# A change to a kernel

A Trainium2 kernel in raw Bass. Each change is traced through the code before it is run; then its result is given, and at the end why.

## The inputs

From the reference program:

~~~python
kernel_name = 'mk_prb_d1_jaxref_r8_a0e742'
~~~

The reference program's inputs, by name, type and shape:

~~~text
L0_attn_X: float32 [8, 256, 128]
L0_attn_W_q: float32 [128, 128]
L0_attn_W_k: float32 [128, 128]
L0_attn_W_v: float32 [128, 128]
L0_attn_b_q: float32 [128]
L0_attn_b_k: float32 [128]
L0_attn_b_v: float32 [128]
L0_ffn_Wqkv: float32 [6, 128, 3072]
L0_ffn_q_scale: float32 [6, 64]
L0_ffn_k_scale: float32 [6, 64]
L0_ffn_Wo: float32 [6, 1024, 128]
L0_ffn_ln_g: float32 [6, 128]
L0_ffn_ln_b: float32 [6, 128]
L0_ffn_W1: float32 [6, 128, 682]
L0_ffn_b1: float32 [6, 682]
L0_ffn_W2: float32 [6, 341, 128]
L0_ffn_b2: float32 [6, 128]
~~~

## The kernel

This version passes the check below. Parts that the changes do not touch are left out, as marked.

~~~python
from contextlib import ExitStack
import concourse.bass as bass
import numpy as np
from concourse import mybir
F32 = mybir.dt.float32
F32R = mybir.dt.float32r
BF16 = mybir.dt.bfloat16
ALU = mybir.AluOpType
ACT = mybir.ActivationFunctionType
AX = mybir.AxisListType
P = 128
SEQS, LEN = 8, 256
TILES = LEN // P
DEPTH, HEADS, DH, WIN = 6, 16, 64, 32
INNER = HEADS * DH
HD = DH // 2
PAIRS = HEADS // 2
HID = int(P * 4 * 2 / 3)
HCH = 3
HLAST = HID - 2 * P
STEPS = DEPTH * SEQS
CH = 512
CHH = CH // DH
QKV = 3 * INNER
WLOADS = 6
WCH = QKV // CH
WPARTS = WCH + 1
MASKED = -1.0e30
DEEP = 6
BLOCK = 256
SPLIT_FROM = 1
PARTS = ((0, 1), (1, 3), (3, SEQS))
QK_BANK, T_BANK = (7, 6, 3, 5, 4, 2, 1, 3), (0, 0, 5, 4, 7, 6, 7, 0)
V_BANK, P_BANK, O_BANK = (2, 5, 1, 0), (7, 1, 7, 1), (5, 6, 4, 4)
S_BANK, W_BANK, H_BANK = ((2, 3), (3, 2)), (4, 6), (0, 5, 6)
XIN_BANK, N_BANK, D_BANK = 6, 4, 1
LAST_N2, LAST_SC = (3, 7), (3, 7)
AHEAD = (0, 1, 2,)
LAST, TAIL = STEPS - 1, STEPS + 2
LAST_D = (D_BANK, 2)
EPS = 1e-5
def nth(per, n, e):
    return max(0, n * per + e)
def upto(per, n, i):
    return max(0, n * (per // 2) + i // 2 + 1)
def done(n):
    return max(0, n + 1)
def live(n):
    return 0 <= n < STEPS
def program(nc, X, Wq, Wk, Wv, bq, bk, bv, Wqkv, q_scale, k_scale, Wo, ln_g, ln_b, W1, b1, W2, b2,
            rot_base, masks, ident_f, out):
    ctx = ExitStack()
    with ctx:
        def sb(name, cols, dt=F32):
            return ctx.enter_context(nc.sbuf_tensor(name, [P, cols], dt))
        def sem(name):
            return ctx.enter_context(nc.semaphore(name))
        def sems(name, k):
            return [sem(f"{name}{i}") for i in range(k)]
# ... lines 60 to 69 left out
        w_2 = sb("w_2", 2 * HCH * P)
        b_1 = sb("b_1", 2 * HCH * DEPTH)
        gain = sb("gain", DEPTH)
        shift = sb("shift", DEPTH)
        rtab = sb("rtab", DEPTH * 4 * TILES * DH)
        xin = sb("xin", 2 * TILES * P)
        xs = sb("xs", 2 * TILES * P)
        x_hi = sb("x_hi", 2 * LEN, F32R)
        x_lo = sb("x_lo", 2 * LEN, F32R)
        sq = sb("sq", 2 * CH)
        parts = sb("parts", 2 * 2 * CH)
        rot = sb("rot", TILES * 4 * CH)
        n2 = sb("n2", TILES * 2 * HEADS)
        n2c = sb("n2c", TILES * 2 * HEADS)
        logs = sb("logs", TILES * 2 * HEADS)
        root = sb("root", TILES * 2 * HEADS)
        half_sq = sb("half_sq", TILES * 2 * HEADS)
        newton = sb("newton", TILES * 2 * HEADS)
        rnorm = sb("rnorm", TILES * 2 * HEADS)
        tiny = sb("tiny", 2)
        minus_half = sb("minus_half", HEADS)
        eps = sb("eps", TILES)
        qt = sb("qt", PAIRS * LEN)
        kt = sb("kt", PAIRS * (WIN + LEN))
        v = sb("v", TILES * INNER)
        vb = sb("vb", TILES * INNER)
        es = sb("es", 2 * CH)
        m8 = sb("m8", 2 * PAIRS)
        s8 = sb("s8", 2 * PAIRS)
        r8 = sb("r8", 2 * PAIRS)
        pz = sb("pz", 2 * PAIRS * P)
        ot = sb("ot", PAIRS * LEN)
        stat = sb("stat", TILES * 6)
        mv = sb("mv", TILES * 2)
        ve = sb("ve", TILES)
        rstd = sb("rstd", TILES)
        xn = sb("xn", TILES * P)
        xg_hi = sb("xg_hi", LEN, F32R)
        xg_lo = sb("xg_lo", LEN, F32R)
        gt = sb("gt", HCH * LEN)
        ht = sb("ht", HCH * LEN)
        place = 0
        def early(cols):
            nonlocal place
            place += cols
            return rot[:, place - cols:place]
        aw = early(3 * P)
        abv = early(P)
        ax = early(LEN)
        aq = early(LEN)
        ak = early(LEN)
        av = early(2 * LEN)
        aprob = early(TILES * LEN)
        apt = early(TILES * LEN)
        scales = early(2 * DEPTH * DH)
        rbase = gt[:, 0:4 * TILES * DH]
        abq = sb("abq", 2)
        st0 = sb("st0", SEQS * TILES * 6)
        mv0 = sb("mv0", SEQS * TILES * 2)
        ve0 = sb("ve0", SEQS * TILES)
        rs0 = sb("rs0", SEQS * TILES)
        am2 = sb("am2", TILES)
        as2 = sb("as2", TILES)
        ar2 = sb("ar2", TILES)
        bank = [ctx.enter_context(nc.psum_tensor(f"bank{i}", [P, CH], F32)) for i in range(8)]
        pF = bank[XIN_BANK]
        pQ = (bank[7], bank[3])
        pT, pS, pP, pO = (bank[i] for i in (0, 1, 2, 4))
        s_first = sem("s_first")
        s_table = sem("s_table")
        s_late = sem("s_late")
        s_x = sems("s_part", len(PARTS))
        s_wq = sems("s_wq", WPARTS)
        s_wh = sem("s_wh")
        s_wl = sem("s_wl")
        s_w = sem("s_w")
        s_zero = sem("s_zero")
        s_whole = sem("s_whole")
        s_xready = sem("s_xready")
        s_xin = sems("s_xin", 2)
        s_xt = sem("s_xt")
        s_xh = sem("s_xh")
        s_xl = sem("s_xl")
        s_qk = sems("s_qk", 8)
        s_vp = sems("s_vp", 4)
        s_sq = sems("s_sq", 2)
        s_rot = sems("s_rot", 2)
        s_n2 = sems("s_n2", 2)
        s_add = sems("s_add", 2)
        s_n2c = sems("s_n2c", TILES)
        s_log = sems("s_log", TILES)
        s_root = sems("s_root", TILES)
# ... lines 162 to 199 left out
        s_a = {k: sem("s_a_" + k) for k in ("t", "x", "qkv", "q", "k", "v", "s", "max", "neg", "exp",
                                            "rec", "pt", "pte", "o", "done")}
        s_ahead = sem("s_ahead")
        s_out = sem("s_out")
        def layer(n):
            return n // SEQS
        def par(n):
            return (n // SEQS) % 2
        def tokens(t, n, T, k=1):
            o = (n % SEQS) * (TILES * P) + T * P
            return t[:, o:o + k * P]
        def buffer(t, n, w):
            return t[:, (n % 2) * w:(n % 2 + 1) * w]
        def width(j):
            return P if j < HCH - 1 else HLAST
        def chunk(l, c):
            if c < WCH:
                return slice((c % 2) * CH, (c % 2 + 1) * CH), slice((l % 2) * QKV + c * CH, (l % 2) * QKV + (c + 1) * CH)
            return slice(2 * CH, 2 * CH + 2 * HID), slice((l % 2) * 2 * HID, (l % 2 + 1) * 2 * HID)
        def heads(a):
            return a.rearrange("p (h c) -> p h c", c=DH)
        rt5 = rtab[:, :].rearrange("p (l z w t c) -> p l z w t c", l=DEPTH, z=2, w=2, t=TILES)
        def over(a, k, w):
            return a.unsqueeze(2).to_broadcast([P, k, w])
# ... lines 224 to 228 left out
        def some(s):
            return 0 <= s < SEQS
        block = ctx.enter_context(nc.Block())
        @block.sync
        def _(sp):
# ... lines 234 to 263 left out
            def qkv_weights(l, c):
                sp.wait_ge(s_wl, max(0, l * WPARTS + c - 1 if c > 1 else (l - 1) * WPARTS + c + 5))
                sp.dma_start(w_new[:, chunk(l, c)[0]], Wqkv[l * P:(l + 1) * P, c * CH:(c + 1) * CH]).then_inc(s_wq[c], 16)
            def up_weights(l):
                sp.wait_ge(s_wl, l * WPARTS)
                sp.dma_start(w_new[:, chunk(l, WCH)[0]], W1[l * P:(l + 1) * P, :]).then_inc(s_wq[WCH], 16)
# ... lines 270 to 275 left out
            for half in range(2):
                for j in range(HCH):
                    o, c = (half * HCH + j) * DEPTH, half * HID + j * P
                    sp.dma_start(b_1[0:width(j), o:o + DEPTH], b1[:, c:c + width(j)].rearrange("l c -> c l"),
                                 allow_slow_non_contiguous=True).then_inc(s_late, 16)
            for l in range(2):
                for part in range(WLOADS):
                    weights(l, part)
            def shifted(n, dst, signal, by_pool=False):
                src = tokens(x_tok, n, 0, TILES).rearrange("p (t c) -> p t c", t=TILES)
                dst = buffer(dst, n, LEN).rearrange("p (t c) -> p t c", t=TILES)
                h = P // 2
                sp.dma_start(dst[16:P, :, h:], src[15:P - 1, :, h:]).then_inc(signal, 16)
                sp.dma_start(dst[1:16, :, h:], src[0:15, :, h:]).then_inc(signal, 16)
                sp.dma_start(dst[0:1, 1, h:], src[P - 1:P, 0, h:]).then_inc(signal, 16)
                if not by_pool:
                    sp.dma_start(dst[:, :, 0:h], src[:, :, 0:h]).then_inc(signal, 16)
            def load_x(n, ahead=False):
                if (n == 0) != ahead:
                    return
                if n < SEQS:
                    sp.wait_ge(s_whole, n + 1)
                else:
                    sp.wait_ge(s_xready, n - SEQS + 1)
                sp.wait_ge(s_xt, nth(1, n, -1))
                shifted(n, xin, s_xin[n % 2])
            def load_xs(n):
                sp.wait_ge(s_mid[0], done(n))
                sp.wait_ge(s_mid[1], done(n))
                sp.wait_ge(s_xn, nth(1, n, -1))
                shifted(n, xs, s_xs[n % 2], True)
            def copy_v0(n):
                for c in range(2):
                    sp.wait_ge(s_v[c], done(n))
                sp.wait_ge(s_av[1], upto(4, n - 1, 1))
                sp.dma_start(vb[WIN:P, 0:INNER], v[0:P - WIN, 0:INNER]).then_inc(s_vb[0], 16)
            def copy_v1(n):
                for c in range(4):
                    sp.wait_ge(s_v[c], done(n))
                sp.wait_ge(s_av[1], upto(4, n - 1, 3))
                sp.dma_start(vb[0:WIN, INNER:], v[P - WIN:P, 0:INNER]).then_inc(s_vb[1], 16)
                sp.dma_start(vb[WIN:P, INNER:], v[0:P - WIN, INNER:]).then_inc(s_vb[1], 16)
            def later_weights(n):
                l, k = n // SEQS + 1, n % SEQS
                if n < SEQS or l >= DEPTH:
                    return
                if k == 0:
                    sp.wait_ge(s_xready, n)
                for part in ((0,), (1,), (2, 3), (4, 5), (), (), (), ())[k]:
                    weights(l, part)
            def later_qkv(n):
# ... lines 327 to 330 left out
                elif k and l + 2 < DEPTH:
                    if k <= WCH:
                        qkv_weights(l + 2, k - WCH + 1)
                    else:
                        up_weights(l + 2)
            sp.wait_ge(s_zero, 2)
            for c in range(2, 4):
                qkv_weights(0, c)
# ... lines 339 to 357 left out
            def store(n):
                q = n % SEQS
                if layer(n) == DEPTH - 1:
                    sp.wait_ge(s_whole, SEQS + q + 1)
                    sp.dma_start(out.rearrange("s (t p) c -> p s t c", p=P)[:, q:q + 1],
                                 tok[:, q:q + 1]).then_inc(s_out, 16)
# ... lines 364 to 368 left out
        NFIRST, NTABLE, NLATE = 7, 3, 9
        @block.gpsimd
        def _(pool):
# ... lines 372 to 377 left out
            g.memset(xin[:, :], 0.0)
            g.memset(xs[:, :], 0.0).then_inc(s_zero, 1)
            def first_powers(i):
                a, b = TILES * PARTS[i][0], TILES * PARTS[i][1]
                pool.wait_ge(s_l0, 2 * b)
                g.tensor_scalar(ve0[:, a:b].unsqueeze(2),
                                mv0[:, 2 * a:2 * b].rearrange("p (k a) -> p k a", a=2)[:, :, 1:2],
                                EPS, 1.0, ALU.add, ALU.mult).then_inc(s_l0p, 1)
                pool.wait_ge(s_l0p, 2 * i + 1)
                g.tensor_tensor(rs0[:, a:b], ve0[:, a:b], minus_half[:, 0:b - a], ALU.pow).then_inc(s_l0p, 1)
# ... lines 388 to 393 left out
            for k in range(4):
                for T in range(TILES):
                    last = g.tensor_tensor(rt[:, :, k, T, :], sc[:, k // 2],
                                           rb[:, k, T, :].unsqueeze(1).to_broadcast([P, DEPTH, DH]), ALU.mult)
            last.then_inc(s_zero, 1)
            def split_lo(l, c):
                pool.wait_ge(s_wh, l * WPARTS + c + 1)
                new, w = chunk(l, c)
                hi, lo = (w_hi, w_lo) if c < WCH else (w1_hi, w1_lo)
                g.tensor_tensor(lo[:, w], w_new[:, new], hi[:, w].bitcast(F32), ALU.subtract).then_inc(s_wl, 1)
            def next_lo(n):
                c = n % SEQS - SPLIT_FROM
                if 0 <= c < WPARTS and layer(n) < DEPTH - 1:
                    split_lo(layer(n) + 1, c)
            def add(n, i):
                pool.wait_ge(s_rot[i % 2], upto(8, n, i))
                pool.wait_ge(s_qt[i], done(n - 1))
                b = (i % 2) * 2 * CH
                halves = "p (h z c) -> p h z c"
                g.tensor_tensor(rot[:, i * CH:(i + 1) * CH].rearrange(halves, z=2, c=HD),
                                parts[:, b:b + CH].rearrange(halves, z=2, c=HD),
                                parts[:, b + CH:b + 2 * CH].rearrange(halves, z=2, c=HD)[:, :, ::-1, :], ALU.add)\
                 .then_inc(s_add[i % 2], 1)
            def scale(n, i):
                T, m = i // 4, i % 4
                pool.wait_ge(s_add[i % 2], upto(8, n, i))
                pool.wait_ge(s_rn[T], done(n))
                c = heads(rot[:, i * CH:(i + 1) * CH])
                r = rnorm[:, T * 2 * HEADS + m * CHH:T * 2 * HEADS + (m + 1) * CHH]
                g.tensor_tensor(c, c, over(r, CHH, DH), ALU.mult).then_inc(s_sc[i], 1)
            def divide(n, u):
                pool.wait_ge(s_rec[u % 2], upto(4, n, u))
                e = heads(es[:, (u % 2) * CH:(u % 2 + 1) * CH])
                g.tensor_tensor(e, e, over(r8[:, (u % 2) * PAIRS:(u % 2 + 1) * PAIRS], PAIRS, DH), ALU.mult)\
                 .then_inc(s_p[u % 2], 1)
            def deviation(n):
                pool.wait_ge(s_mv, 2 * n + 2)
                g.tensor_tensor(ve[:, :].unsqueeze(2), mv[:, :].rearrange("p (k a) -> p k a", a=2)[:, :, 1:2],
                                eps[:, :].unsqueeze(2), ALU.add).then_inc(s_ve, 1)
                pool.wait_ge(s_ve, n + 1)
                g.tensor_tensor(rstd[:, :], ve[:, :], minus_half[:, 0:TILES], ALU.pow).then_inc(s_rstd, 1)
            def normalise(n):
                pool.wait_ge(s_rstd, n + 1)
                pool.wait_ge(s_xnt, n)
                x = buffer(xs, n, LEN)
                for T in range(TILES):
                    last = g.tensor_scalar(xn[:, T * P:(T + 1) * P], x[:, T * P:(T + 1) * P], mv[:, 2 * T:2 * T + 1],
                                           rstd[:, T:T + 1], ALU.subtract, ALU.mult)
                last.then_inc(s_xn, 1)
            def lower_half(n):
                for T in range(TILES):
                    pool.wait_ge(s_mid[T], done(n))
                pool.wait_ge(s_xn, nth(1, n, -1))
                src = tokens(x_tok, n, 0, TILES).rearrange("p (t c) -> p t c", t=TILES)
                dst = buffer(xs, n, LEN).rearrange("p (t c) -> p t c", t=TILES)
                g.tensor_scalar(dst[:, :, 0:P // 2], src[:, :, 0:P // 2], 0.0, 1.0, ALU.add, ALU.mult)\
                 .then_inc(s_xs[n % 2], 16)
            for c in range(WPARTS):
                split_lo(0, c)
            def iteration(n):
# ... lines 454 to 472 left out
                if live(n - 1):
                    scale(n - 1, 1)
                    scale(n - 1, 0)
                    scale(n - 1, 2)
                    add(n - 1, 6)
                if live(n - 4):
                    normalise(n - 4)
                if live(n - 2):
                    divide(n - 2, 2)
                if live(n - 1):
                    scale(n - 1, 3)
                    add(n - 1, 7)
                if live(n - 2):
                    divide(n - 2, 3)
                if live(n - 3):
                    lower_half(n - 3)
                if live(n):
                    add(n, 0)
                    add(n, 1)
            for n in range(TAIL + 1):
                iteration(n)
            deviation(LAST)
        @block.scalar
        def _(act):
            a = nc.scalar
            for dst, src in ((aw[:, 0:P], Wq), (aw[:, P:2 * P], Wk), (aw[:, 2 * P:3 * P], Wv),
                             (abq[:, 0:1], bq.rearrange("(p a) -> p a", a=1)),
                             (abq[:, 1:2], bk.rearrange("(p a) -> p a", a=1)),
                             (abv[:, :], bv.partition_broadcast(P))):
                act.dma_start(dst, src).then_inc(s_first, 16)
            act.wait_ge(s_first, 16 * NFIRST)
            a.activation(as2[:, :], ident[:, 0:TILES], ACT.Exp)
            def first_copy_p(s):
                act.wait_ge(s_a["pt"], nth(1, s, 1))
                act.wait_ge(s_a["o"], nth(1, s - 1, 1))
                a.activation(apt[:, :], pP[:, :], ACT.Copy).then_inc(s_a["pte"], 1)
            def first_copy_x(s):
                act.wait_ge(s_a["t"], nth(1, s, 1))
                act.wait_ge(s_a["qkv"], nth(3, s - 1, 3))
                a.activation(ax[:, :], pT[:, 0:LEN], ACT.Copy).then_inc(s_a["x"], 1)
            def first_bias(s):
                act.wait_ge(s_a["qkv"], nth(3, s, 1))
                act.wait_ge(s_a["s"], nth(1, s - 1, 1))
                a.activation(aq[:, :], pQ[0][:, 0:LEN], ACT.Identity, bias=abq[:, 0:1]).then_inc(s_a["q"], 1)
                act.wait_ge(s_a["qkv"], nth(3, s, 2))
                a.activation(ak[:, :], pQ[1][:, 0:LEN], ACT.Identity, bias=abq[:, 1:2]).then_inc(s_a["k"], 1)
            def first_exps(s):
                act.wait_ge(s_a["neg"], nth(1, s, 1))
                act.wait_ge(s_a["pt"], nth(1, s - 1, 1))
                act.wait_ge(s_a["rec"], nth(1, s - 1, 1))
                for T in range(TILES):
                    a.activation(aprob[:, T * LEN:(T + 1) * LEN], pS[:, T * LEN:(T + 1) * LEN], ACT.Exp,
                                 scale=float(P) ** -0.5, bias=am2[:, T:T + 1],
                                 accum_out=as2[:, T:T + 1]).then_inc(s_a["exp"], 1)
            def first_attention(s):
                if some(s - 1):
                    first_copy_p(s - 1)
                if some(s + 1):
                    first_copy_x(s + 1)
                if some(s):
                    first_exps(s)
                if some(s + 1):
                    first_bias(s + 1)
            def split_hi(l, c):
                act.wait_ge(s_wq[c], 16 * (l + 1))
                if l > 1:
                    last = (l - 1) * SEQS - 1
                    if c == WCH:
                        for j in range(HCH):
                            act.wait_ge(s_hid[j], done(last))
                    for k in range(2):
                        if c < 4:
                            act.wait_ge(s_qk[c + 4 * k], done(last))
                        elif c < WCH:
                            act.wait_ge(s_vp[c - 4 + 2 * k], done(last))
                new, w = chunk(l, c)
                a.activation((w_hi if c < WCH else w1_hi)[:, w], w_new[:, new], ACT.Copy).then_inc(s_wh, 1)
            def next_hi(n):
                c = n % SEQS - SPLIT_FROM
                if 0 <= c < WPARTS and layer(n) < DEPTH - 1:
                    split_hi(layer(n) + 1, c)
            def take_x(n, ahead=False):
                if (n == 0) != ahead:
                    return
                act.wait_ge(s_xt, done(n))
                act.wait_ge(s_vp[2], done(n - 2))
                a.activation(buffer(x_hi, n, LEN), bank[XIN_BANK][:, 0:LEN], ACT.Copy).then_inc(s_xh, 1)
            for s in range(-1, SEQS - 1):
                first_attention(s)
                if 0 <= s < WPARTS:
                    split_hi(0, s)
            first_copy_p(SEQS - 2)
            take_x(0, True)
            first_exps(SEQS - 1)
            first_copy_p(SEQS - 1)
            act.wait_ge(s_late, 16 * NLATE)
            act.wait_ge(s_zero, 2)
            def exp_and_log():
                a.add_instruction(mybir.InstLoadActFuncSet(name=nc.get_next_instruction_name(),
                                                           engine=mybir.EngineType.Activation, act_func_set_id=6))
            def square(n, i):
                act.wait_ge(s_qk[i], done(n))
                act.wait_ge(s_n2[i % 2], upto(8, n, i - 2))
                a.activation(sq[:, (i % 2) * CH:(i % 2 + 1) * CH], bank[QK_BANK[i]][:, :], ACT.Square)\
                 .then_inc(s_sq[i % 2], 1)
            def copy_v(n, k):
                T = k // 2
                act.wait_ge(s_vp[k], done(n))
                act.wait_ge(s_av[0], upto(4, n - 1, 2 * T))
                act.wait_ge(s_vb[1], 32 * n)
                if T == 0:
                    act.wait_ge(s_vb[0], 16 * n)
                a.activation(v[:, k * CH:(k + 1) * CH], bank[V_BANK[k]][:, :], ACT.Copy).then_inc(s_v[k], 1)
            def take_qk(n, i):
                T, m = i // 4, i % 4
                act.wait_ge(s_qt[i], done(n))
                act.wait_ge(s_s[0 if T == 0 and m < 2 else 1], done(n - 1))
                pr = slice(4 * (m % 2), 4 * (m % 2) + 4)
                if m < 2:
                    dst = qt3[:, pr, T * P:(T + 1) * P]
                else:
                    dst = kt3[:, pr, WIN + T * P:WIN + (T + 1) * P]
                a.activation(dst, bank[T_BANK[i]][:, :].rearrange("p (a t) -> p a t", a=4), ACT.Copy)\
                 .then_inc(s_qte[i], 1)
            def norms(T):
                return slice(T * 2 * HEADS, (T + 1) * 2 * HEADS)
            def guard(n, T):
                act.wait_ge(s_n2[LAST_N2[T] % 2], upto(8, n, LAST_N2[T]))
                act.wait_ge(s_newton[T], done(n - 1))
                a.activation(n2c[:, norms(T)], n2[:, norms(T)], ACT.Relu, bias=tiny[:, 0:1]).then_inc(s_n2c[T], 1)
            def logarithm(n, T):
                act.wait_ge(s_n2c[T], done(n))
                a.activation(logs[:, norms(T)], n2c[:, norms(T)], ACT.Ln, bias=tiny[:, 1:2]).then_inc(s_log[T], 1)
            def first_root(n, T):
                act.wait_ge(s_log[T], done(n))
                act.wait_ge(s_rn[T], done(n - 1))
                a.activation(root[:, norms(T)], logs[:, norms(T)], ACT.Exp, scale=-0.5).then_inc(s_root[T], 1)
            def half_square(n, T):
                act.wait_ge(s_root[T], done(n))
                act.wait_ge(s_newton[T], done(n - 1))
                a.activation(half_sq[:, norms(T)], root[:, norms(T)], ACT.Square, scale=0.5 ** 0.5)\
                 .then_inc(s_half[T], 1)
            def freed(*uses):
                for signal, n, *place in uses:
                    if live(n):
                        act.wait_ge(signal, upto(place[0], n, place[1]) if place else done(n))
                        return
            def seed(n, T, b):
                first = 128 * int(T == 0 and b == 1)
                a.activation(bank[S_BANK[T][b]][:, :].rearrange("p (h c) -> p h c", h=PAIRS // 2),
                             mask[:, first:first + 128].unsqueeze(1).to_broadcast([P, PAIRS // 2, 128]), ACT.Copy)\
                 .then_inc(s_seed[T], 1)
            def exps(n, u):
                act.wait_ge(s_sub[u % 2], upto(4, n, u))
                e = es[:, (u % 2) * CH:(u % 2 + 1) * CH]
                a.activation(e, e, ACT.Exp, scale=8.0).then_inc(s_exp[u % 2], 1)
            def take_p(n, u):
                act.wait_ge(s_pt[u % 2], upto(4, n, u))
                act.wait_ge(s_av[u % 2], upto(4, n, u - 2))
                for s in range(2):
                    r = slice(64 * s, 64 * s + 64)
                    last = a.activation(pz4[r, u % 2, s, :], bank[P_BANK[u]][r, :], ACT.Copy)
                last.then_inc(s_pte[u % 2], 1)
            def take_o(n, u):
                T, al = u // 2, 1 - u % 2
                act.wait_ge(s_av[u % 2], upto(4, n, u))
                act.wait_ge(s_wo[T], done(n - 1))
                a.activation(ot6[:, :, T, :, al, :], bank[O_BANK[u]][:, :].rearrange("p (a s q) -> p a s q", a=PAIRS, s=2),
                             ACT.Copy).then_inc(s_ot[u], 1)
            def affine(n):
                act.wait_ge(s_xnt, done(n))
                for j in range(HCH):
                    act.wait_ge(s_hid[j], done(n - 1))
                act.wait_ge(s_xg, n)
                l = layer(n)
                a.activation(xg_hi[:, :], bank[N_BANK][:, 0:LEN], ACT.Identity, bias=shift[:, l:l + 1],
                             scale=gain[:, l:l + 1]).then_inc(s_xgh, 1)
            def affine2(n):
                l = layer(n)
                act.wait_ge(s_xnt, done(n))
                a.activation(bank[N_BANK][:, LEN:2 * LEN], bank[N_BANK][:, 0:LEN], ACT.Identity, bias=shift[:, l:l + 1],
                             scale=gain[:, l:l + 1]).then_inc(s_xgf, 1)
            def gelu(n, j):
                act.wait_ge(s_hid[j], done(n))
                act.wait_ge(s_hm[j], done(n - 1))
                w, o = width(j), (HCH + j) * DEPTH + layer(n)
                a.activation(gt[0:w, j * LEN:(j + 1) * LEN], bank[H_BANK[j]][0:w, LEN:2 * LEN], ACT.Gelu,
                             bias=b_1[0:w, o:o + 1]).then_inc(s_gg[j], 1)
# ... lines 661 to 772 left out
        def _(dve):
            d = nc.vector
            d.memset(vb[:, :], 0.0)
            def first_moments(i):
                a, b = TILES * PARTS[i][0], TILES * PARTS[i][1]
                dve.wait_ge(s_x[i], 16)
                for k in range(a, b):
                    d.bn_stats(st0[:, k * 6:(k + 1) * 6], acc[:, k * P:(k + 1) * P]).then_inc(s_l0, 1)
                dve.wait_ge(s_l0, a + b)
                for k in range(a, b):
                    d.bn_aggr(mv0[:, k * 2:(k + 1) * 2], st0[:, k * 6:(k + 1) * 6]).then_inc(s_l0, 1)
# ... lines 784 to 786 left out
            def first_normalise(s):
                for k in range(TILES * s, TILES * (s + 1)):
                    last = d.tensor_scalar(x_tok[:, k * P:(k + 1) * P], acc[:, k * P:(k + 1) * P],
                                           mv0[:, 2 * k:2 * k + 1], rs0[:, k:k + 1], ALU.subtract, ALU.mult)
                last.then_inc(s_whole, 1)
            def first_maxima(s):
                dve.wait_ge(s_a["s"], nth(1, s, 1))
                dve.wait_ge(s_a["exp"], nth(2, s - 1, 2))
                d.tensor_reduce(am2[:, :], pS[:, :].rearrange("p (t k) -> p t k", t=TILES), op=ALU.max, axis=AX.X)\
                 .then_inc(s_a["max"], 1)
                dve.wait_ge(s_a["max"], nth(1, s, 1))
                d.tensor_scalar(am2[:, :], am2[:, :], -float(P) ** -0.5, None, ALU.mult).then_inc(s_a["neg"], 1)
            def first_bias(s):
                dve.wait_ge(s_a["qkv"], nth(3, s, 3))
                dve.wait_ge(s_a["o"], nth(1, s - 2, 1))
                d.tensor_tensor(av[:, bass.ds((s % 2) * LEN, LEN)].rearrange("p (t c) -> p t c", t=TILES),
                                pF[:, 0:LEN].rearrange("p (t c) -> p t c", t=TILES),
                                abv[:, :].unsqueeze(1).to_broadcast([P, TILES, P]), ALU.add).then_inc(s_a["v"], 1)
            def first_add(s):
                dve.wait_ge(s_a["rec"], nth(1, s, 1))
                dve.wait_ge(s_a["o"], nth(1, s, 1))
                for T in range(TILES):
                    o = acc[:, bass.ds(s * LEN + T * P, P)]
                    last = d.scalar_tensor_tensor(out=o, in0=pO[:, T * P:(T + 1) * P], scalar=ar2[:, T:T + 1],
                                                  in1=o, op0=ALU.mult, op1=ALU.add)
                last.then_inc(s_a["done"], 1)
            def first_reciprocals(s):
                dve.wait_ge(s_a["exp"], nth(2, s, 2))
                dve.wait_ge(s_a["done"], nth(1, s - 1, 1))
                d.reciprocal(ar2[:, :], as2[:, :]).then_inc(s_a["rec"], 1)
            def first_attention(s):
                if some(s):
                    first_maxima(s)
                if some(s + 2):
                    first_normalise(s + 2)
                if some(s + 1):
                    first_bias(s + 1)
                if some(s - 1):
                    first_add(s - 1)
                if some(s):
                    first_reciprocals(s)
            dve.wait_ge(s_l0p, 2)
            first_normalise(0)
            for i in range(1, len(PARTS)):
                first_moments(i)
            dve.wait_ge(s_first, 16 * NFIRST)
            def rest(n, ahead=False):
                if (n == 0) != ahead:
                    return
                dve.wait_ge(s_xh, done(n))
                d.tensor_tensor(buffer(x_lo, n, LEN), bank[XIN_BANK][:, 0:LEN], buffer(x_hi, n, LEN).bitcast(F32),
                                ALU.subtract).then_inc(s_xl, 1)
            for s in range(-1, SEQS - 1):
                for i in range(1, len(PARTS)):
                    if s + 2 == PARTS[i][0]:
                        dve.wait_ge(s_l0p, 2 * i + 2)
                first_attention(s)
                if s == 2:
                    dve.wait_ge(s_late, 16 * NLATE)
            first_maxima(SEQS - 1)
            rest(0, True)
            first_add(SEQS - 2)
            first_reciprocals(SEQS - 1)
            first_add(SEQS - 1)
            dve.wait_ge(s_zero, 2)
            def rotate(n, i):
                T, z, b = i // 4, i % 4 // 2, (i % 2) * 2 * CH
                dve.wait_ge(s_sq[i % 2], upto(8, n, i))
                dve.wait_ge(s_add[i % 2], upto(8, n, i - 2))
                d.tensor_tensor(parts[:, b:b + 2 * CH].rearrange("p (w h c) -> p w h c", w=2, c=DH),
                                heads(bank[QK_BANK[i]][:, :]).unsqueeze(1).to_broadcast([P, 2, CHH, DH]),
                                rt5[:, layer(n), z, :, T, :].unsqueeze(2).to_broadcast([P, 2, CHH, DH]), ALU.mult)\
                 .then_inc(s_rot[i % 2], 1)
            def squares(n, i):
                T, m, b = i // 4, i % 4, (i % 2) * CH
                dve.wait_ge(s_sq[i % 2], upto(8, n, i))
                dve.wait_ge(s_n2c[T], done(n - 1))
                d.tensor_reduce(n2[:, T * 2 * HEADS + m * CHH:T * 2 * HEADS + (m + 1) * CHH],
                                heads(sq[:, b:b + CH]), op=ALU.add, axis=AX.X).then_inc(s_n2[i % 2], 1)
            def norms(T):
                return slice(T * 2 * HEADS, (T + 1) * 2 * HEADS)
            def newton_half(n, T):
                dve.wait_ge(s_half[T], done(n))
                d.scalar_tensor_tensor(out=newton[:, norms(T)], in0=n2c[:, norms(T)], scalar=1e-24,
                                       in1=half_sq[:, norms(T)], op0=ALU.add, op1=ALU.mult).then_inc(s_newton[T], 1)
            def newton_root(n, T):
                dve.wait_ge(s_newton[T], done(n))
                dve.wait_ge(s_sc[LAST_SC[T]], done(n - 1))
                d.scalar_tensor_tensor(out=rnorm[:, norms(T)], in0=newton[:, norms(T)], scalar=1.5,
                                       in1=root[:, norms(T)], op0=ALU.subtract, op1=ALU.mult).then_inc(s_rn[T], 1)
            def eight(t, u):
                return t[:, (u % 2) * PAIRS:(u % 2 + 1) * PAIRS]
            def maxima(n, u):
                dve.wait_ge(s_s[u // 2], done(n))
                d.tensor_reduce(eight(m8, u), heads(bank[S_BANK[u // 2][u % 2]][:, :]), op=ALU.max, axis=AX.X)\
                 .then_inc(s_max[u % 2], 1)
            def less_max(n, u):
                dve.wait_ge(s_max[u % 2], upto(4, n, u))
                dve.wait_ge(s_pt[u % 2], upto(4, n, u - 2))
                d.tensor_tensor(heads(es[:, (u % 2) * CH:(u % 2 + 1) * CH]), heads(bank[S_BANK[u // 2][u % 2]][:, :]),
                                over(eight(m8, u), PAIRS, DH), ALU.subtract).then_inc(s_sub[u % 2], 1)
            def sums(n, u):
                dve.wait_ge(s_exp[u % 2], upto(4, n, u))
                d.tensor_reduce(eight(s8, u), heads(es[:, (u % 2) * CH:(u % 2 + 1) * CH]), op=ALU.add, axis=AX.X)\
                 .then_inc(s_sum[u % 2], 1)
            def reciprocals(n, u):
                dve.wait_ge(s_sum[u % 2], upto(4, n, u))
                dve.wait_ge(s_p[u % 2], upto(4, n, u - 2))
                d.reciprocal(eight(r8, u), eight(s8, u)).then_inc(s_rec[u % 2], 1)
            def middle(n, T):
                dve.wait_ge(s_wo[T], done(n))
                o = tokens(x_tok, n, T)
                d.tensor_tensor(o, bank[W_BANK[T]][:, 0:P], o, ALU.add).then_inc(s_mid[T], 1)
            def stats(n):
                dve.wait_ge(s_xs[n % 2], 64 * (n // 2) + 64)
                x = buffer(xs, n, LEN)
                for T in range(TILES):
                    d.bn_stats(stat[:, T * 6:(T + 1) * 6], x[:, T * P:(T + 1) * P]).then_inc(s_st, 1)
            def moments(n):
                dve.wait_ge(s_st, 2 * n + 2)
                dve.wait_ge(s_xn, n)
                for T in range(TILES):
                    d.bn_aggr(mv[:, T * 2:(T + 1) * 2], stat[:, T * 6:(T + 1) * 6]).then_inc(s_mv, 1)
            def xg_lo_part(n):
                dve.wait_ge(s_xgh, done(n))
                dve.wait_ge(s_xgf, done(n))
                d.tensor_tensor(xg_lo[:, :], bank[N_BANK][:, LEN:2 * LEN], xg_hi[:, :].bitcast(F32), ALU.subtract)\
                 .then_inc(s_xg, 1)
            def gated(n, j):
                dve.wait_ge(s_gg[j], done(n))
                dve.wait_ge(s_down, n)
                w, o, c = width(j), j * DEPTH + layer(n), slice(j * LEN, (j + 1) * LEN)
                d.scalar_tensor_tensor(out=ht[0:w, c], in0=bank[H_BANK[j]][0:w, 0:LEN], scalar=b_1[0:w, o:o + 1],
                                       in1=gt[0:w, c], op0=ALU.add, op1=ALU.mult).then_inc(s_hm[j], 1)
            def finish(n):
                dve.wait_ge(s_down, n + 1)
                o = tokens(x_tok, n, 0, TILES)
                d.tensor_tensor(o, bank[D_BANK][:, 0:LEN], o, ALU.add).then_inc(s_xready, 1)
                if layer(n) == DEPTH - 1:
                    dve.wait_ge(s_xready, n + 1)
                    r = tokens(acc, n, 0, TILES)
                    d.tensor_tensor(r, r, o, ALU.add).then_inc(s_whole, 1)
            def iteration(n):
                if live(n - 2):
# ... lines 931 to 1010 left out
            def normalise_last():
                dve.wait_ge(s_rstd, LAST + 1)
                dve.wait_ge(s_xnt, LAST)
                x = buffer(xs, LAST, LEN)
                for T in range(TILES):
                    last = d.tensor_scalar(xn[:, T * P:(T + 1) * P], x[:, T * P:(T + 1) * P], mv[:, 2 * T:2 * T + 1],
                                           rstd[:, T:T + 1], ALU.subtract, ALU.mult)
                last.then_inc(s_xn, 1)
            def sum_ahead():
                for T in range(TILES):
                    dve.wait_ge(s_mid[T], done(LAST))
                r = tokens(acc, LAST, 0, TILES)
                d.tensor_tensor(r, r, tokens(x_tok, LAST, 0, TILES), ALU.add).then_inc(s_ahead, 1)
            def finish_last():
                dve.wait_ge(s_down, LAST + 1)
                dve.wait_ge(s_ahead, 1)
                for T in range(TILES):
                    r = tokens(acc, LAST, T)
                    last = d.tensor_tensor(r, bank[LAST_D[T]][:, 0:P], r, ALU.add)
                last.then_inc(s_whole, 1)
# ... lines 1031 to 1049 left out
            gated(LAST, 1)
            gated(LAST, 0)
            gated(LAST, 2)
            finish_last()
        @block.tensor
        def _(pe):
            t = nc.tensor
            def mm(o, l, r, start=True, stop=True):
                return t.matmul(o, l, r, start=start, stop=stop, skip_group_check=True)
            pe.wait_ge(s_first, 16 * NFIRST)
            def first_turn_p(s):
                pe.wait_ge(s_a["exp"], nth(2, s, 2))
                pe.wait_ge(s_a["pte"], nth(1, s - 1, 1))
                for k in range(TILES):
                    for T in range(TILES):
                        last = t.transpose(pP[:, (k * TILES + T) * P:(k * TILES + T + 1) * P],
                                           aprob[:, T * LEN + k * P:T * LEN + (k + 1) * P], ident[:, :])
                last.then_inc(s_a["pt"], 1)
            def first_turn_x(s):
                pe.wait_ge(s_whole, nth(1, s, 1))
                pe.wait_ge(s_a["x"], nth(1, s - 1, 1))
                for T in range(TILES):
                    last = t.transpose(pT[:, T * P:(T + 1) * P], x_tok[:, s * LEN + T * P:s * LEN + (T + 1) * P], ident[:, :])
                last.then_inc(s_a["t"], 1)
            def first_scores(s):
                pe.wait_ge(s_a["q"], nth(1, s, 1))
                pe.wait_ge(s_a["k"], nth(1, s, 1))
                pe.wait_ge(s_a["exp"], nth(2, s - 1, 2))
                for T in range(TILES):
                    last = mm(pS[:, T * LEN:(T + 1) * LEN], aq[:, T * P:(T + 1) * P], ak[:, :])
                last.then_inc(s_a["s"], 1)
            def first_values(s):
                pe.wait_ge(s_a["pte"], nth(1, s, 1))
                pe.wait_ge(s_a["v"], nth(1, s, 1))
                pe.wait_ge(s_a["done"], nth(1, s - 1, 1))
                for T in range(TILES):
                    for k in range(TILES):
                        last = mm(pO[:, T * P:(T + 1) * P], apt[:, (k * TILES + T) * P:(k * TILES + T + 1) * P],
                                  av[:, bass.ds((s % 2) * LEN + k * P, P)], start=k == 0, stop=k == TILES - 1)
                last.then_inc(s_a["o"], 1)
            def first_project(s):
                pe.wait_ge(s_a["x"], nth(1, s, 1))
                pe.wait_ge(s_a["q"], nth(1, s - 1, 1))
                pe.wait_ge(s_a["k"], nth(1, s - 1, 1))
                pe.wait_ge(s_a["v"], nth(1, s - 1, 1))
                mm(pQ[0][:, 0:LEN], aw[:, 0:P], ax[:, :]).then_inc(s_a["qkv"], 1)
                mm(pQ[1][:, 0:LEN], aw[:, P:2 * P], ax[:, :]).then_inc(s_a["qkv"], 1)
                for T in range(TILES):
                    last = mm(pF[:, T * P:(T + 1) * P], ax[:, T * P:(T + 1) * P], aw[:, 2 * P:3 * P])
                last.then_inc(s_a["qkv"], 1)
            def first_attention(s):
                if some(s - 1):
                    first_turn_p(s - 1)
                if some(s + 1):
                    first_turn_x(s + 1)
                if some(s):
                    first_scores(s)
                if some(s + 1):
                    first_project(s + 1)
                if some(s - 1):
                    first_values(s - 1)
            def take_in(n, ahead=False):
                if (n == 0) != ahead:
                    return
                pe.wait_ge(s_xin[n % 2], 64 * (n // 2) + 64)
                x = buffer(xin, n, LEN)
                for T in range(TILES):
                    last = t.transpose(bank[XIN_BANK][:, T * P:(T + 1) * P], x[:, T * P:(T + 1) * P], ident[:, :])
                last.then_inc(s_xt, 1)
            def product(n, o, T, c):
                w0 = (layer(n) % 2) * QKV + c * CH
                x, w = slice(T * P, (T + 1) * P), slice(w0, w0 + CH)
                hi, lo = buffer(x_hi, n, LEN), buffer(x_lo, n, LEN)
                mm(o[:, :], hi[:, x], w_hi[:, w], stop=False)
                mm(o[:, :], hi[:, x], w_lo[:, w], start=False, stop=False)
                return mm(o[:, :], lo[:, x], w_hi[:, w], start=False)
            def project(n, i, ahead=False):
                if (n == 0 and i in AHEAD) != ahead:
                    return
                pe.wait_ge(s_xl, done(n))
                if n % SEQS == 0:
                    pe.wait_ge(s_wl, layer(n) * WPARTS + i % 4 + 1)
                product(n, bank[QK_BANK[i]], i // 4, i % 4).then_inc(s_qk[i], 1)
            for s in range(-1, SEQS - 1):
                first_attention(s)
            last = SEQS - 1
            first_turn_p(last - 1)
            first_scores(last)
            pe.wait_ge(s_a["v"], SEQS)
            take_in(0, True)
            first_values(last - 1)
            pe.wait_ge(s_a["q"], SEQS)
            pe.wait_ge(s_a["k"], SEQS)
            for i in AHEAD:
                project(0, i, True)
            first_turn_p(last)
            first_values(last)
            pe.wait_ge(s_a["done"], SEQS)
            pe.wait_ge(s_zero, 2)
            pe.wait_ge(s_w, 2 * 16 * WLOADS)
            def freed(*uses):
                for signal, n, *place in uses:
                    if live(n):
                        pe.wait_ge(signal, upto(place[0], n, place[1]) if place else done(n))
                        return
            def align_block(slot):
                t.addr_align(BLOCK, offset=slot, max_nops=0)
            def project_v(n, k):
                pe.wait_ge(s_xl, done(n))
                if n % SEQS == 0:
                    pe.wait_ge(s_wl, layer(n) * WPARTS + 4 + k % 2 + 1)
                product(n, bank[V_BANK[k]], k // 2, 4 + k % 2).then_inc(s_vp[k], 1)
            def turn_qk(n, i):
                pe.wait_ge(s_sc[i], done(n))
                for k in range(4):
                    last = t.transpose(bank[T_BANK[i]][:, k * P:(k + 1) * P],
                                       rot[:, i * CH + k * P:i * CH + (k + 1) * P], ident[:, :])
                last.then_inc(s_qt[i], 1)
            def scores(n, T):
# ... lines 1169 to 1185 left out
            def turn_p(n, u):
                pe.wait_ge(s_p[u % 2], upto(4, n, u))
                for k in range(4):
                    c = (u % 2) * CH + k * P
                    last = t.transpose(bank[P_BANK[u]][:, k * P:(k + 1) * P], es[:, c:c + P], ident[:, :])
                last.then_inc(s_pt[u % 2], 1)
            def values(n, u):
                T, al = u // 2, 1 - u % 2
                pe.wait_ge(s_pte[u % 2], upto(4, n, u))
                if al:
                    for k in range(2 * T, 2 * T + 2):
# ... lines 1197 to 1206 left out
            def project_out(n, T):
                if n % SEQS == 0:
                    pe.wait_ge(s_w, (layer(n) + 1) * 16 * WLOADS)
                pe.wait_ge(s_ot[2 * T], done(n))
                pe.wait_ge(s_ot[2 * T + 1], done(n))
# ... lines 1212 to 1216 left out
            def turn_normal(n):
                pe.wait_ge(s_xn, done(n))
                for T in range(TILES):
                    last = t.transpose(bank[N_BANK][:, T * P:(T + 1) * P], xn[:, T * P:(T + 1) * P], ident[:, :])
                last.then_inc(s_xnt, 1)
            def hidden(n, j):
                pe.wait_ge(s_xg, done(n))
                if n % SEQS == 0:
                    pe.wait_ge(s_wl, (layer(n) + 1) * WPARTS)
                for half in range(2):
                    w0 = (par(n) * 2 + half) * HID + j * P
# ... lines 1228 to 1348 left out
            def down_last():
                for z, j in enumerate((1, 0, 2)):
                    pe.wait_ge(s_hm[j], done(LAST))
                    for T in range(TILES):
                        k = width(j) + (j == HCH - 1)
                        c, w = j * LEN + T * P, (par(LAST) * HCH + j) * P
                        last = mm(bank[LAST_D[T]][:, 0:P], ht[0:k, c:c + P], w_2[0:k, w:w + P],
                                  start=z == 0, stop=z == HCH - 1)
                last.then_inc(s_down, 1)
# ... lines 1358 to 1399 left out
            freed((s_xready, LAST - 1))
            pe.wait_ge(s_sub[1], upto(4, LAST, 3))
            pe.wait_ge(s_sub[0], upto(4, LAST, 2))
            down_last()
def constants():
# ... lines 1405 to 1424 left out
_INS = ["X", "W_q", "W_k", "W_v", "b_q", "b_k", "b_v"]
_FFN = ["Wqkv", "q_scale", "k_scale", "Wo", "ln_g", "ln_b", "W1", "b1", "W2", "b2"]
_FLAT = {"Wqkv": (DEPTH * P, QKV), "Wo": (DEPTH * INNER, P), "W1": (DEPTH * P, 2 * HID), "W2": (DEPTH * HID, P)}
def kernel(**inputs):
# ... lines 1429 to 1439 left out
    args = [nc.dram_tensor(n, a.shape, mybir.dt.from_np(a.dtype), kind="ExternalInput").ap()
            for n, a in arrays.items()]
    out = nc.dram_tensor("out", (SEQS, LEN, P), F32, kind="ExternalOutput").ap()
# ... lines 1443 to 1446 left out
~~~

## The check

Each version is built for the chip and then run in the instruction-level simulator with its race detector on. The run must end, and the outputs must be finite and agree with the reference within bounds. A version can fail by a data race, a semaphore race, a deadlock, NaN or inf, wrong values, a read of memory that it has not written, or a refusal by the build. The simulator fills memory that was never written with NaN and refuses most reads of bytes that still belong to an earlier tile.

## Change 1, to the kernel above

~~~diff
--- before.py
+++ after.py
@@ -35,7 +35,7 @@
 S_BANK, W_BANK, H_BANK = ((2, 3), (3, 2)), (4, 6), (0, 5, 6)
 XIN_BANK, N_BANK, D_BANK = 6, 4, 1
 LAST_N2, LAST_SC = (3, 7), (3, 7)
-AHEAD = (0, 1, 2,)
+AHEAD = (0, 1, 2, 3)
 LAST, TAIL = STEPS - 1, STEPS + 2
 LAST_D = (D_BANK, 2)
 EPS = 1e-5
@@ -112,16 +112,16 @@
         def early(cols):
             nonlocal place
             place += cols
-            return rot[:, place - cols:place]
+            return ot[:, place - cols:place]
         aw = early(3 * P)
         abv = early(P)
         ax = early(LEN)
         aq = early(LEN)
         ak = early(LEN)
         av = early(2 * LEN)
-        aprob = early(TILES * LEN)
-        apt = early(TILES * LEN)
-        scales = early(2 * DEPTH * DH)
+        aprob = es[:, 0:TILES * LEN]
+        apt = es[:, TILES * LEN:2 * TILES * LEN]
+        scales = rot[:, 6 * CH:6 * CH + 2 * DEPTH * DH]
         rbase = gt[:, 0:4 * TILES * DH]
         abq = sb("abq", 2)
         st0 = sb("st0", SEQS * TILES * 6)
@@ -132,9 +132,9 @@
         as2 = sb("as2", TILES)
         ar2 = sb("ar2", TILES)
         bank = [ctx.enter_context(nc.psum_tensor(f"bank{i}", [P, CH], F32)) for i in range(8)]
-        pF = bank[XIN_BANK]
-        pQ = (bank[7], bank[3])
-        pT, pS, pP, pO = (bank[i] for i in (0, 1, 2, 4))
+        pT, pF = bank[0][:, 0:LEN], bank[0][:, LEN:2 * LEN]
+        pQ = (bank[5][:, 0:LEN], bank[5][:, LEN:2 * LEN])
+        pS, pP, pO = (bank[i] for i in (1, 2, 4))
         s_first = sem("s_first")
         s_table = sem("s_table")
         s_late = sem("s_late")
@@ -511,10 +511,9 @@
                 act.wait_ge(s_a["qkv"], nth(3, s - 1, 3))
                 a.activation(ax[:, :], pT[:, 0:LEN], ACT.Copy).then_inc(s_a["x"], 1)
             def first_bias(s):
-                act.wait_ge(s_a["qkv"], nth(3, s, 1))
+                act.wait_ge(s_a["qkv"], nth(3, s, 2))
                 act.wait_ge(s_a["s"], nth(1, s - 1, 1))
                 a.activation(aq[:, :], pQ[0][:, 0:LEN], ACT.Identity, bias=abq[:, 0:1]).then_inc(s_a["q"], 1)
-                act.wait_ge(s_a["qkv"], nth(3, s, 2))
                 a.activation(ak[:, :], pQ[1][:, 0:LEN], ACT.Identity, bias=abq[:, 1:2]).then_inc(s_a["k"], 1)
             def first_exps(s):
                 act.wait_ge(s_a["neg"], nth(1, s, 1))
@@ -557,24 +556,32 @@
                 act.wait_ge(s_xt, done(n))
                 act.wait_ge(s_vp[2], done(n - 2))
                 a.activation(buffer(x_hi, n, LEN), bank[XIN_BANK][:, 0:LEN], ACT.Copy).then_inc(s_xh, 1)
+            def square(n, i, ahead=False):
+                if (n == 0 and i in AHEAD) != ahead:
+                    return
+                act.wait_ge(s_qk[i], done(n))
+                act.wait_ge(s_n2[i % 2], upto(8, n, i - 2))
+                a.activation(sq[:, (i % 2) * CH:(i % 2 + 1) * CH], bank[QK_BANK[i]][:, :], ACT.Square)\
+                 .then_inc(s_sq[i % 2], 1)
             for s in range(-1, SEQS - 1):
                 first_attention(s)
                 if 0 <= s < WPARTS:
                     split_hi(0, s)
+                if s == 4:
+                    take_x(0, True)
+                if s == 5:
+                    square(0, 0, True)
+                    square(0, 1, True)
             first_copy_p(SEQS - 2)
-            take_x(0, True)
+            square(0, 2, True)
             first_exps(SEQS - 1)
+            square(0, 3, True)
             first_copy_p(SEQS - 1)
             act.wait_ge(s_late, 16 * NLATE)
             act.wait_ge(s_zero, 2)
             def exp_and_log():
                 a.add_instruction(mybir.InstLoadActFuncSet(name=nc.get_next_instruction_name(),
                                                            engine=mybir.EngineType.Activation, act_func_set_id=6))
-            def square(n, i):
-                act.wait_ge(s_qk[i], done(n))
-                act.wait_ge(s_n2[i % 2], upto(8, n, i - 2))
-                a.activation(sq[:, (i % 2) * CH:(i % 2 + 1) * CH], bank[QK_BANK[i]][:, :], ACT.Square)\
-                 .then_inc(s_sq[i % 2], 1)
             def copy_v(n, k):
                 T = k // 2
                 act.wait_ge(s_vp[k], done(n))
@@ -836,6 +843,24 @@
                 dve.wait_ge(s_xh, done(n))
                 d.tensor_tensor(buffer(x_lo, n, LEN), bank[XIN_BANK][:, 0:LEN], buffer(x_hi, n, LEN).bitcast(F32),
                                 ALU.subtract).then_inc(s_xl, 1)
+            def rotate(n, i, ahead=False):
+                if (n == 0 and i in AHEAD) != ahead:
+                    return
+                T, z, b = i // 4, i % 4 // 2, (i % 2) * 2 * CH
+                dve.wait_ge(s_sq[i % 2], upto(8, n, i))
+                dve.wait_ge(s_add[i % 2], upto(8, n, i - 2))
+                d.tensor_tensor(parts[:, b:b + 2 * CH].rearrange("p (w h c) -> p w h c", w=2, c=DH),
+                                heads(bank[QK_BANK[i]][:, :]).unsqueeze(1).to_broadcast([P, 2, CHH, DH]),
+                                rt5[:, layer(n), z, :, T, :].unsqueeze(2).to_broadcast([P, 2, CHH, DH]), ALU.mult)\
+                 .then_inc(s_rot[i % 2], 1)
+            def squares(n, i, ahead=False):
+                if (n == 0 and i in AHEAD) != ahead:
+                    return
+                T, m, b = i // 4, i % 4, (i % 2) * CH
+                dve.wait_ge(s_sq[i % 2], upto(8, n, i))
+                dve.wait_ge(s_n2c[T], done(n - 1))
+                d.tensor_reduce(n2[:, T * 2 * HEADS + m * CHH:T * 2 * HEADS + (m + 1) * CHH],
+                                heads(sq[:, b:b + CH]), op=ALU.add, axis=AX.X).then_inc(s_n2[i % 2], 1)
             for s in range(-1, SEQS - 1):
                 for i in range(1, len(PARTS)):
                     if s + 2 == PARTS[i][0]:
@@ -843,26 +868,21 @@
                 first_attention(s)
                 if s == 2:
                     dve.wait_ge(s_late, 16 * NLATE)
+                if s == 4:
+                    rest(0, True)
+            dve.wait_ge(s_zero, 2)
+            rotate(0, 0, True)
+            squares(0, 0, True)
             first_maxima(SEQS - 1)
-            rest(0, True)
+            rotate(0, 1, True)
+            squares(0, 1, True)
             first_add(SEQS - 2)
+            rotate(0, 2, True)
             first_reciprocals(SEQS - 1)
+            squares(0, 2, True)
             first_add(SEQS - 1)
-            dve.wait_ge(s_zero, 2)
-            def rotate(n, i):
-                T, z, b = i // 4, i % 4 // 2, (i % 2) * 2 * CH
-                dve.wait_ge(s_sq[i % 2], upto(8, n, i))
-                dve.wait_ge(s_add[i % 2], upto(8, n, i - 2))
-                d.tensor_tensor(parts[:, b:b + 2 * CH].rearrange("p (w h c) -> p w h c", w=2, c=DH),
-                                heads(bank[QK_BANK[i]][:, :]).unsqueeze(1).to_broadcast([P, 2, CHH, DH]),
-                                rt5[:, layer(n), z, :, T, :].unsqueeze(2).to_broadcast([P, 2, CHH, DH]), ALU.mult)\
-                 .then_inc(s_rot[i % 2], 1)
-            def squares(n, i):
-                T, m, b = i // 4, i % 4, (i % 2) * CH
-                dve.wait_ge(s_sq[i % 2], upto(8, n, i))
-                dve.wait_ge(s_n2c[T], done(n - 1))
-                d.tensor_reduce(n2[:, T * 2 * HEADS + m * CHH:T * 2 * HEADS + (m + 1) * CHH],
-                                heads(sq[:, b:b + CH]), op=ALU.add, axis=AX.X).then_inc(s_n2[i % 2], 1)
+            rotate(0, 3, True)
+            squares(0, 3, True)
             def norms(T):
                 return slice(T * 2 * HEADS, (T + 1) * 2 * HEADS)
             def newton_half(n, T):
@@ -1068,6 +1088,7 @@
             def first_turn_x(s):
                 pe.wait_ge(s_whole, nth(1, s, 1))
                 pe.wait_ge(s_a["x"], nth(1, s - 1, 1))
+                pe.wait_ge(s_a["v"], nth(1, s - 1, 1))
                 for T in range(TILES):
                     last = t.transpose(pT[:, T * P:(T + 1) * P], x_tok[:, s * LEN + T * P:s * LEN + (T + 1) * P], ident[:, :])
                 last.then_inc(s_a["t"], 1)
@@ -1132,16 +1153,19 @@
                 product(n, bank[QK_BANK[i]], i // 4, i % 4).then_inc(s_qk[i], 1)
             for s in range(-1, SEQS - 1):
                 first_attention(s)
+                if s == 4:
+                    take_in(0, True)
+                if s == 5:
+                    project(0, 0, True)
+                    project(0, 1, True)
             last = SEQS - 1
             first_turn_p(last - 1)
             first_scores(last)
-            pe.wait_ge(s_a["v"], SEQS)
-            take_in(0, True)
+            project(0, 2, True)
             first_values(last - 1)
             pe.wait_ge(s_a["q"], SEQS)
             pe.wait_ge(s_a["k"], SEQS)
-            for i in AHEAD:
-                project(0, i, True)
+            project(0, 3, True)
             first_turn_p(last)
             first_values(last)
             pe.wait_ge(s_a["done"], SEQS)
~~~

### Trace

1. The hunks in order.
- `AHEAD` gains 3, so `project(0, 3)` moves into the prologue.
- `early` now carves `ot`. `aprob` and `apt` move to `es`, and `scales` to `rot[:, 3072:3840]`.
- PSUM: `pT` and `pF` share bank 0, `pQ` is the two halves of bank 5, and `pS`, `pP`, `pO` stay at 1, 2, 4.
- ACT `first_bias` waits once for `nth(3, s, 2)`.
- `square` is defined earlier with an `ahead` flag. `take_x(0)` moves to s==4, and four squares are placed in the prologue.
- DVE: `rotate` and `squares` gain the flag. `rest(0)` moves to s==4, `dve.wait_ge(s_zero, 2)` moves up, and four pairs are interleaved.
- PE: `first_turn_x` gains a wait on `v`. `take_in(0)` moves to s==4, projects 0 and 1 to s==5, and 2 and 3 follow the loop. `pe.wait_ge(s_a["v"], SEQS)` is removed.

2. Space. `aw` 384 + `abv` 128 + `ax` 256 + `aq` 256 + `ak` 256 + `av` 512 = 1792 columns, and `ot` has PAIRS * LEN = 2048. `es` has 1024, exactly 512 for `aprob` and 512 for `apt`. `scales` ends at 3072 + 768 = 3840 of 4096 in `rot`. No view leaves its tensor, and no tensor is added.

3. Does bank 0 now collide between `pT` and `pF`? PE writes `pT(s)` after `s_a["x"]` >= s and the new `s_a["v"]` >= s, so DVE has finished reading `pF(s-1)`. ACT reads `pT(s)` after `t` >= s+1, which itself comes after that DVE read. PE writes `pF(s)` in `first_project(s)` after `x` >= s+1, so ACT's read is over. DVE reads `pF(s)` after `qkv` >= 3s+3. For s=0 all previous-trip waits are 0 and nothing earlier exists; for s=7 the waits are v >= 7 and x >= 8. The chain is closed by the added line.

4. Bank 5 as `pQ`. Both matmuls increment `qkv`, giving 3s+1 and 3s+2. ACT waits for 3s+2 before its first read, so PE no longer writes there while ACT reads; the third product goes to bank 0. The next `first_project` waits `q` and `k` >= s+1. Each product is a single start=True matmul, so clearing the bank's written bits harms no partial sum.

5. `project(0, 3)` writes `QK_BANK[3]` = 5. It follows `pe.wait_ge(s_a["q"], SEQS)` and the same for `k`, so the last `pQ` reads are complete. `project(0, 0)` uses bank 7 and `project(0, 2)` bank 3, neither of which is used by the prologue now. `project(0, 1)` uses bank 6 = XIN_BANK and waits `s_xl` >= 1, raised by `rest(0)`, which itself waited for `s_xh`; both reads of bank 6 are over.

6. What did the removed `v` >= 8 wait protect? It guarded old `pF` in bank 6 against `take_in`. `pF` is no longer there. Bank 0 is next used in the main part, after `first_values(7)` waited `v` >= 8.

7. Does s==4 deadlock? PE finishes `first_attention(4)`, needing only ACT and DVE work of trips up to 4, then waits `s_xin[0]` >= 64. The DMA needs `s_whole` >= 1 and, by program order, `s_zero` >= 2. Where `load_x(0, True)` stands among lines 339 to 357 is not shown. If it follows `qkv_weights(0, 5)`, that asks `s_wl` >= 4, which requires ACT's `split_hi(0, 3)` at s=3, before the s=4 point. `up_weights(0)` asks 0. ACT waits `s_xt` >= 1 and DVE waits `s_xh` >= 1, in a line without a way back.

8. s==5. `project(0, 0)` and `project(0, 1)` want `s_wl` >= 1 and 2, from splits at ACT trips 0 and 1. `square(0, 0)` waits `s_n2[0]` >= upto(8,0,-2) = 0, and `square(0, 1)` waits 0. Both can run before any `squares`.

9. Tail on the engines. ACT: copy_p(6), square 2, exps(7), square 3, copy_p(7). DVE: rotate 0, squares 0, maxima(7), rotate 1, squares 1, add(6), rotate 2, reciprocals(7), squares 2, add(7), rotate 3, squares 3.
- `square(0, 2)` needs `s_n2[0]` >= 1 from squares 0, whose input came at s==5, and `project(0, 2)`, which follows scores(7).
- maxima(7) needs exp >= 14 and scores(7), both available.
- add(6) needs `o` >= 7: values(6) waits `pte` >= 7 from copy_p(6), ahead of square 2.
- reciprocals(7) needs exp >= 16, behind square 2 only.
- `square(0, 3)` needs `s_n2[1]` >= 1 from squares 1, and `project(0, 3)` after values(6).
- add(7) needs `o` >= 8: copy_p(7) after square 3. No loop arises.

10. Could the Pool block DVE? `rotate(0, 2)` waits `s_add[0]` >= upto(8,0,0) = 1, and `rotate(0, 3)` waits `s_add[1]` >= 1. These are `add(0, 0)` and `add(0, 1)` at the end of Pool iteration 0, after seven `split_lo`. The seventh needs `s_wh` >= 7 from ACT at s=6, ahead of square 2. The `live(n-1)` groups are skipped at n=0. Lines 454 to 472 are not shown, but both adds stand in the printed tail of iteration 0. Satisfied.

11. The Pool now writes `rot` while the first attention still runs. Is anything of the prologue in `rot`? Only `scales` at 3072 on, read by the Pool itself before the second `s_zero` increment; `rotate` comes after `s_zero` >= 2, so `add(0, 6)` is ordered behind it. This explains the move of the other buffers.

12. Reuse of `es` and `ot`. DVE `less_max(0, u)` writes `es` after `first_add(7)` waited `o` >= 8, hence after PE's last reads of `aprob` and `apt`. `take_o(0, u)` writes `ot` after `s_av`, which follows all prologue reads on PE, and `abv`'s DVE reader precedes the scores chain. Any other early writer would be in lines not shown, such as 372 to 377.

13. `sq` and `parts`. Square 2 overwrites `sq` half 0 after squares 0; `rotate(0, 2)` overwrites `parts` half 0 after `add(0, 0)`. ACT and DVE reads of a QK bank are separated by `s_sq`. `rt5` is complete through `s_zero`. `b_1` and the norms are unaffected.

14. Main loop. For n=0 and i in 0..3 all four functions return early, so counts stay 1 per call. `turn_qk(0, 2)` into bank 5 needs `s_sc[2]`, hence norms and `squares(0, 3)`, which follows `rotate(0, 3)`. Whether `project_v(0, 1)` into bank 5 is placed after project 3 with its `freed` wait is in the unprinted `iteration`.

15. Weighing. No fault was found on printed lines. The riskiest new access is the DVE and ACT sharing of bank 0, closed by `pe.wait_ge(s_a["v"], nth(1, s - 1, 1))`; next is bank 5 under `project(0, 3)`, closed by the `q` and `k` waits. The remaining risk is an unseen order in `iteration`. The forecast is that the version passes.

Verdict before the run: it passes the check (chance of passing: 85 in 100).

### Result

The version passed the check.

## Why change 1 passed

A near version failed with a data race:

~~~text
PsumBankConflict: PSUM bank conflict (core 0): Activation READ(bank5) and the earlier PE WRITE(bank5) both use PSUM bank 5, partitions 0-31, and nothing orders them: the earlier instruction is PE instruction #4 and engine Activation is only synchronized with PE instructions through #3.
Prior Instruction I-18540 :  PE Matmult out=[dt.float32@bank5_set+256:[[512, 128], [1, 256]]] in=[dt.float32@ot_set+512:[[2048, 128], [1, 256]], dt.float32@ot_set+128:[[2048, 128], [1, 128]]] start_tensor_calc=True stop_tensor_calc=True tile_size=(128, 128) tile_position=(0, 0)  update:S[s_a_qkv]++1
[cut]
~~~

From that version to this one:

~~~diff
--- before.py
+++ after.py
@@ -512,8 +512,7 @@
                 a.activation(ax[:, :], pT[:, 0:LEN], ACT.Copy).then_inc(s_a["x"], 1)
             def first_bias(s):
-                act.wait_ge(s_a["qkv"], nth(3, s, 1))
+                act.wait_ge(s_a["qkv"], nth(3, s, 2))
                 act.wait_ge(s_a["s"], nth(1, s - 1, 1))
                 a.activation(aq[:, :], pQ[0][:, 0:LEN], ACT.Identity, bias=abq[:, 0:1]).then_inc(s_a["q"], 1)
-                act.wait_ge(s_a["qkv"], nth(3, s, 2))
                 a.activation(ak[:, :], pQ[1][:, 0:LEN], ACT.Identity, bias=abq[:, 1:2]).then_inc(s_a["k"], 1)
             def first_exps(s):
@@ -1090,4 +1089,5 @@
                 pe.wait_ge(s_whole, nth(1, s, 1))
                 pe.wait_ge(s_a["x"], nth(1, s - 1, 1))
+                pe.wait_ge(s_a["v"], nth(1, s - 1, 1))
                 for T in range(TILES):
                     last = t.transpose(pT[:, T * P:(T + 1) * P], x_tok[:, s * LEN + T * P:s * LEN + (T + 1) * P], ident[:, :])
~~~

The easiest place to break was bank 5, where `pQ` now packs both projections. ACT's `first_bias` reads the first half while PE may still be writing the second. Both halves lie in one bank on the same partitions, and the Trainium skill's PSUM page calls simultaneous access there a collision even at disjoint columns.

The line that holds it is `act.wait_ge(s_a["qkv"], nth(3, s, 2))` before the `aq` read. Both matmuls into bank 5 have then completed; the third product goes to bank 0. PE returns to bank 5 only after `q` and `k` of the previous trip.

The near version waited for `nth(3, s, 1)` there. For s=0 PE issues two transposes and the first matmul, #1 to #3, then the second matmul, #4, writing `bank5_set+256`. A wait for 1 covers PE's instructions only through #3, exactly what the message says. The conflict rule is the message's; the half-bank layout is the code's.

The other differing line, the `v` wait in `first_turn_x`, guards bank 0. DVE raises `s_whole` in `first_normalise(s)` before `first_bias(s-1)` reads `pF`, so `s_whole` could not order PE's next `pT` write behind that read. The message does not name this pair; its race in the near version is not run.

On a chip. No chip run of this version is shown, and a pass in the simulator leaves that open.

The trace in hindsight. Step 4 decided it: ACT waits for 3s+2 before its first bank 5 read, the very wait that the near version lacked. Step 3 closed the other differing line. Step 15 ranked bank 0 and the `project(0, 3)` write above that ACT read, which the run shows to be the reported fault.

Step 7 rightly put `load_x(0, True)` after the `s_zero` wait, since no call is printed between its definition and that wait, but its place among the later unprinted lines stayed open. Step 11 rested on the unprinted definition of `sc`, step 12 on unprinted early writers and step 14 on the unprinted `iteration`. The pass settles for the simulator that these places give no reported deadlock or race; it does not show where those lines stand.

To carry over. When two matmul outputs that had separate PSUM banks are packed into one on the same partitions, the first reader's wait must cover every write to that bank that does not itself wait for the reader, not only the write of its own half; and a buffer moved next to another in that bank needs the other's reader waited for before the next write.
